# A change to a kernel

A Trainium2 kernel in raw Bass. Each change is traced through the code before it is run; then its result is given, and at the end why.

## The inputs

From the reference program:

~~~python
kernel_name = 'mk_seq_postln_d2_jaxref_r8_61a16f'
~~~

The reference program's inputs, by name, type and shape:

~~~text
L0_attn_hidden_states: float32 [4, 1024, 128]
L0_attn_Wq: float32 [128, 128]
L0_attn_Wk: float32 [128, 128]
L0_attn_Wv: float32 [128, 128]
L0_attn_conv_q: float32 [128, 4]
L0_attn_conv_k: float32 [128, 4]
L0_attn_conv_v: float32 [128, 4]
L0_attn_Wb: float32 [4, 128]
L0_attn_Wmix: float32 [4, 128]
L0_attn_norm_w: float32 [32]
L0_attn_Wo: float32 [128, 128]
L0_ffn_router_w: float32 [8, 128]
L0_ffn_w1: float32 [8, 256, 128]
L0_ffn_w2: float32 [8, 128, 256]
L1_attn_a_param: float32 [128]
L1_attn_w_in: float32 [8, 16, 16]
L1_attn_w_a: float32 [8, 16, 16]
L1_ffn_w1_w: float32 [512, 128]
L1_ffn_w1_s: float32 [512]
L1_ffn_w2_w: float32 [512, 128]
L1_ffn_w2_s: float32 [512]
L1_ffn_h1_w: float32 [512, 512]
L1_ffn_h1_s: float32 [512]
L1_ffn_h2_w: float32 [512, 512]
L1_ffn_h2_s: float32 [512]
L1_ffn_w3_w: float32 [128, 512]
L1_ffn_w3_s: float32 [128]
~~~

## The kernel

This version passes the check below. Parts that the changes do not touch are left out, as marked.

~~~python
from contextlib import ExitStack
import numpy as np
import concourse.bass as bass
import concourse.mybir as mybir
from concourse.alu_op_type import AluOpType as ALU
F32 = mybir.dt.float32
F32R = mybir.dt.float32r
U32 = mybir.dt.uint32
ACT = mybir.ActivationFunctionType
AX = mybir.AxisListType
B, L, D = 4, 1024, 128
NH, DK, C = 4, 32, 32
TOK = 128
NT = L // TOK
W = B * TOK
CN = TOK // C
CT = B * CN
NC = NT * CT
TAPS = 4
HALO = TAPS - 1
E, HID = 8, 256
# ... lines 22 to 29 left out
PIECES = ((0, 1), (2, 3), (4, 5), (6, 7), (8,), (9, 10), (11, 12, 13), (14, 15, 16), (17, 18))
# ... lines 31 to 39 left out
def build(nc, io):
    ctx = ExitStack()
    with ctx:
# ... lines 43 to 89 left out
        pk = sb("pk", [128, CT, NPACK, C])
# ... lines 91 to 97 left out
        tb = sb("tb", [128, B, CN, C])
        texp = sb("texp", [128, 2, B, NH, C])
        spread = sb("spread", [128, 8, NH, C])
        sexp = sb("sexp", [128, B, NH, DK])
        qpc = sb("qpc", [128, B, 2, C])
# ... lines 103 to 118 left out
        kkp = over("kkp", [128, 2 * CT, C], F32, at_fa)
        apm02 = over("apm", [128, C, C], F32, at_fa + 4096)
        apms = [apm02, over("apm1", [128, C, C], F32, at_wfl - 4 * WF + 8192), apm02, over("apm3", [128, C, C], F32, at_xth)]
        tpms = [over("tpm", [128, C, C], F32, at_fa + 8192), over("tpm3", [128, C, C], F32, at_xs)]
        ttps = [over("ttp", [128, 2 * CT, C], F32, at_fa + 12288), over("ttp3", [128, 2 * CT, C], F32, at_xth)]
# ... lines 124 to 127 left out
        pk1, pk2 = (over(n, [128, CT, NPACK, C], F32, at) for n, at in (("pk1", i1), ("pk2", at_fb)))
# ... lines 129 to 133 left out
        kspread = [[spread[:, :, :, :], texp[:, :, :, :, :].rearrange("p s b h c -> p (s b) h c")],
                   [gb[:, :, :].rearrange("p s (g h c) -> p (s g) h c", h=NH, c=C),
                    over("spread1", [128, 8, NH, C], F32, at_fb + 12288)[:, :, :, :]]]
# ... lines 137 to 216 left out
        def steps(half):
            return range(0, 16) if half == 0 else range(16, C - 1)
        def pack_slot(t):
            return 0 if t == 0 else 1 if t in (1, 3) else 2
        def schedule(eng, ramps, dense, tails):
# ... lines 222 to 230 left out
            with eng.Fori(3, NT - 2) as t:
                tails(t - 1, t, t + 1, t - 2)
                dense(t + 1, t + 2, t - 1)
            tails(NT - 3, NT - 2, NT - 1, NT - 4)
            dense(NT - 1, None, NT - 3)
            tails(NT - 2, NT - 1, None, NT - 3)
            dense(None, None, NT - 2)
            tails(NT - 1, None, None, NT - 2)
            dense(None, None, NT - 1)
            tails(None, None, None, NT - 1)
        @block.sync
        def _(sp):
# ... lines 243 to 260 left out
            def load_piece(p):
                need(sp, "ws_lo", max([q + 1 for q in range(p) if PIECE_BUF[q] == PIECE_BUF[p]], default=0))
                if p == 1:
                    sp.wait_ge(S["wtap_f"], 1)
                sp.dma_start(buf_of(p)[:, :], part_of(p, io["wm"], io["wf"])).then_inc(S[f"ws_in{PIECE_BUF[p]}"], 16)
# ... lines 266 to 276 left out
                need(sp, "pk_stored", 16 * (t - 1))
                sp.dma_start(io["pack"][:, t * CT + c0:(t + 1) * CT, :, :], pks[t][:, c0:, 1:, :])\
                    .then_inc(S["pk_stored"], 16)
            def store_tt(p):
                need(sp, "t_ready", p + 1)
                need(sp, "tt_stored", 16 * p)
                sp.dma_start(io["tt"][:, 2 * p * CT:2 * (p + 1) * CT, :], ttps[p // 3][:, :, :]).then_inc(S["tt_stored"], 16)
            sp.dma_start(wqkv[:, :, :], io["wqkv"]).then_inc(S["conv_in"], 16)
            sp.dma_start(conv[:, :, :, :], io["conv"]).then_inc(S["conv_in"], 16)
            load_xs(0)
            sp.dma_start(wsm[:, :, :], io["wsm"]).then_inc(S["w_in"], 16)
            sp.dma_start(vec[:, :], io["vec"]).then_inc(S["w_in"], 16)
            sp.dma_start(cst[:, :], io["cst"]).then_inc(S["cst_in"], 16)
            sp.dma_start(wr[:, :], io["wr"]).then_inc(S["fw_in"], 16)
            sp.dma_start(iota[:, :], io["iota"]).then_inc(S["fw_in"], 16)
            for p in PIECES[0]:
                load_piece(p)
            load_x(0)
            load_xs(1)
            for t in range(LEAD - 1):
                load_xs(t + 2)
                for p in PIECES[t + 1]:
                    load_piece(p)
                if t:
                    store_pack(t)
            load_piece(PIECES[LEAD][0])
            load_xs(LEAD + 1)
            store_pack(LEAD - 1)
            store_tt(0)
            def load_next(t):
                sp.wait_ge(S["tt_stored"], 16 * t)
                sp.wait_ge(S["pk_stored"], 16 * t)
                load_tile(t)
            def ramp1(a, s):
                load_piece(PIECES[s][1])
                for p in PIECES[s + 1][:2]:
                    load_piece(p)
                store_pack(s)
            def ramp2(a, s):
                load_xs(s + 1)
                load_next(a + 1)
                load_piece(PIECES[s][2])
                load_piece(PIECES[s + 1][0])
                store_tt(1)
                load_piece(PIECES[s + 1][1])
                store_pack(s)
            def ramp3(m, a, s):
                load_next(a + 1)
                store_pack(s)
            def dense(m, a, f, inv=0):
                if isinstance(m, int) and m == 0:
                    for p in PIECES[NT - 1][2:] + PIECES[NT]:
                        load_piece(p)
                if inv == 1:
                    store_tt(2)
                if inv == 5:
                    store_tt(3)
                    sp.wait_ge(S["tt_stored"], 64)
            def tails(f, m, a, l, inv=0):
                if a is not None and (not isinstance(a, int) or a < NT - 1):
                    if isinstance(a, int) and a == 3:
                        sp.wait_ge(S["tt_stored"], 48)
                    load_tile(a + 1)
                if l is not None:
                    store_out(l)
            schedule(sp, (ramp1, ramp2, ramp3), dense, tails)
            sp.wait_ge(*after("out_stored", 16 * NT))
        @block.tensor
        def _(pe):
            def mm(out, lhsT, rhs, start=True, stop=True, skip=False):
                return P.matmul(out, lhsT, rhs, start=start, stop=stop, skip_group_check=skip)
            def mm3(out, wh, wl, xh, xl, start=True, stop=True):
                mm(out, wh, xl, start=start, stop=False)
                mm(out, wl, xh, start=False, stop=False)
                return mm(out, wh, xh, start=False, stop=stop)
            def flat(ap):
                return ap.rearrange("p h c -> p (h c)")
            def beta(t):
                pe.wait_ge(S["xs_in"], 16 * t + 16)
                if t <= LEAD:
                    need(pe, "bt_ready", t)
                elif t != LEAD + 1:
                    need(pe, "gram_read", 2 * t)
                    if t == NT - 1:
                        pe.wait_ge(*after("gb_ready", E))
                mm(by_seq(bank[beta_bank(t)][:, :]), wsm[:, 0, :], xs[:, :, HALO:HALO + TOK]).then_inc(S["beta_proj"], 1)
            def project(t, m):
                pe.wait_ge(S["xt_ready"], t + 1)
                if (t, m) == (LEAD, 2):
                    pe.wait_ge(S["bt_ready"], LEAD + 1)
                elif t <= LEAD:
                    need(pe, "qkv_act", 3 * (t - 1) + m + 1)
                elif m < 2:
                    need(pe, "rs_ln", 2 * (t - 1) + m + 1)
                    if t == NT - 1:
                        pe.wait_ge(*after("gelu_done", 3 * E))
                elif t != LEAD + 1:
                    need(pe, "gram_read", 2 * (t - 1) + 1)
                    if t == NT - 1:
                        pe.wait_ge(*after("yg_ready", E))
                o = project_bank(t, m)
                xh, xl = xsh[x_slot(t)], xsl[x_slot(t)]
                for k in range(TAPS):
                    i = mm3(by_seq(bank[o][:, :]), wtaph[:, m, k, :], wtapl[:, m, k, :],
                            xh[:, :, k:k + TOK], xl[:, :, k:k + TOK], start=k == 0, stop=k == TAPS - 1)
                i.then_inc(S["qkv_proj"], 1)
            def squares(t):
                for m in range(2):
                    pe.wait_ge(S["sq_done"], 2 * t + m + 1)
                    if t > 1:
                        need(pe, "rs_ln", 2 * (t - 1) + m + 1)
                    mm(bank[squares_bank(t) + m][:, :], head_w, squ[slot(t)][m]).then_inc(S["ss_done"], 1)
            def gram(t, g):
                pe.wait_ge(S["kq_done"], 2 * t + 2)
                if t < 2:
                    pe.wait_ge(S["kexp_pool" if g else "kexp_done"], t + 1)
                else:
                    pe.wait_ge(S["kexp_done"], 2 * t + g - 1)
                need(pe, "gram_read", 2 * (t - 1) + g + 1)
                if t == 0:
                    pe.wait_ge(S["rs_ln"], 4)
                if t > LEAD + 1:
                    pe.wait_ge(*((S["bt_ready"], t + 1) if g else (S["qkv_act"], 3 * t + 3)))
                for c in range(8):
                    i = mm(bank[6 + g][:, c * 64:(c + 1) * 64], flat(kspread[slot(t)][g][:, c, :, :]),
                           flat(pks[t][:, g * 8 + c, SK:SQ + 1, :]))
                i.then_inc(S["gram_done"], 1)
            pe.wait_ge(S["w_in"], 32)
            pe.wait_ge(S["wtap_done"], 1)
            beta(0)
            for m in range(3):
                project(0, m)
            pe.wait_ge(S["cst_in"], 16)
            mm(bank[6][:, 0:D], vec[:, V_S3:V_S3 + 1].broadcast_to([128, 128]), ident).then_inc(S["s3_row"], 1)
            pe.wait_ge(S["s3_read"], 1)
            squares(0)
            beta(1)
            project(1, 0)
            project(1, 1)
            squares(1)
            project(1, 2)
            beta(2)
# ... lines 419 to 427 stand in the diff
                if t + 1 < LEAD:
                    beta(t + 1)
                    for m in range(3):
                        project(t + 1, m)
                else:
                    beta(t + 1)
                    project(t + 1, 0)
                    project(t + 1, 1)
                gram(t, 0)
                gram(t, 1)
            pe.wait_ge(S["s_zero"], 1)
            pe.wait_ge(S["fw_in"], 32)
            pe.wait_ge(S["qkv_act"], 3 * LEAD)
            pe.wait_ge(S["bt_ready"], LEAD)
            def mean_product(n, t, src, bk):
                pe.wait_ge(S["y" + n], t + 1)
                mm(bank[bk][:, :], mean_w, src[:, :]).then_inc(S["mu" + n], 1)
            def var_product(n, t, src, bk):
                pe.wait_ge(S["sq" + n], t + 1)
                mm(bank[bk][:, :], mean_w, src[:, :]).then_inc(S["var" + n], 1)
            def delta_wu(t, n):
                pe.wait_ge(S["texp_ready"], CN * t + n + 1)
                pe.wait_ge(S["pk_loaded"], 16 * t)
                pe.wait_ge(*after("wu_ready", CN * t + n))
                for b in range(B):
                    i = mm(bank[0][:, b * 64:(b + 1) * 64], flat(texp[:, n % 2, b, :, :]),
                           flat(pk[:, b * CN + n, SKT:SVT + 1, :]))
                i.then_inc(S["m2_done"], 1)
            def delta_attn(t, n):
                k = CN * t + n
                pe.wait_ge(*after("wu_ready", k + 1))
                pe.wait_ge(*after("qp_step", 2 * k))
                for b in range(B):
                    i = mm(bank[1][:, b * 64:(b + 1) * 64], flat(spread[:, 2 * b, :, :]),
                           flat(pk[:, b * CN + n, SATT:SKT + 1, :]))
                i.then_inc(S["m4_done"], 1)
                pe.wait_ge(*after("o_copied", k))
                for b in range(B):
                    mm(bank[2][:, b * 64:(b + 1) * 64], flat(spread[:, 2 * b + 1, :, :]),
# ... lines 467 to 482 left out
            def gate_rows(t, e):
                pe.wait_ge(*after("gt_ready", t + 1))
                pe.wait_ge(*after("gb_ready", E * t + e))
                mm(bank[7][:, :], sel[:, e:e + 1].broadcast_to([128, 128]), gtT[:, :]).then_inc(S["gbp_done"], 1)
            def down(t, e):
                pe.wait_ge(*after("lo0", E * t + e + 1))
                pe.wait_ge(*after("yg_ready", E * t + e))
                for c in range(HC):
                    if c == 1:
                        pe.wait_ge(*after("lo1", E * t + e + 1))
                    o, sh, sl = O_DN + (e * HC + c) * 128, high_slot(e) + c, low_slot(e) + c
                    i = mm3(bank[6][:, :], wmh[:, o:o + 128], wml[:, o:o + 128], fbh[:, sh, :], fbl[:, sl, :],
                            start=c == 0, stop=c == HC - 1)
                i.then_inc(S["dn_done"], 1)
            def mix_gate(a):
                pe.wait_ge(S["x_in"], 16 * a + 16)
                mm(by_seq(bank[3][:, :]), wsm[:, 1, :], xv).then_inc(S["mixl_done"], 1)
            def head_sums(a):
                pe.wait_ge(S["osq_done"], a + 1)
                pe.wait_ge(*after("o_copied", CN * a + CN))
                mm(bank[2][:, :], head_w, a2[:, :]).then_inc(S["oss_done"], 1)
            def attention_out(a):
                pe.wait_ge(S["og_done"], a + 1)
                mm(by_seq(bank[3][:, :]), centre_w[:, :], xv, stop=False)
                mm(bank[3][:, :], wsm[:, 2, :], a3[:, :], start=False).then_inc(S["wo_done"], 1)
            def attention_var(a):
                pe.wait_ge(S["ors_done"], 2 * a + 2)
                var_product("1", a, a2, 2)
            def lru_gates(m):
                pe.wait_ge(S["x2"], m + 1)
                mm(bank[0][:, :], wsm[:, 3, :], x2[:, :]).then_inc(S["lru_proj"], 1)
                mm(bank[1][:, :], wsm[:, 4, :], x2[:, :]).then_inc(S["lru_proj"], 1)
            def router(a):
                pe.wait_ge(S["x1_hi"], 2 * a + 1)
                for b in range(B):
                    i = mm(bank[2][:, b * E:(b + 1) * E], x1[:, b * TOK:(b + 1) * TOK], wr[:, :])
                i.then_inc(S["r_done"], 1)
            def gate_turn(a):
                pe.wait_ge(S["gate_ready"], a + 1)
                for b in range(B):
# ... lines 523 to 548 stand in the diff
                pe.wait_ge(S["wo_cen"], 1)
                pe.wait_ge(S["cen_ready"], 1)
                head_sums(a)
                squares(s)
                project(s, 2)
                attention_out(a)
                attention_var(a)
                gram(s, 0)
                router(a)
                gram(s, 1)
                gate_turn(a)
            def ramp3(m, a, s):
                head_sums(a)
                var_product("2", m, m2, 1)
                project(s, 0)
                project(s, 1)
                attention_out(a)
                lru_gates(m)
                squares(s)
                attention_var(a)
                project(s, 2)
                beta(s)
                router(a)
                pe.wait_ge(S["lru_t"], 2 * m + 2)
                mean_product("3", m, m1, 0)
                gram(s, 0)
                gram(s, 1)
                gate_turn(a)
                var_product("3", m, m2, 1)
                pe.wait_ge(*after("d3", m + 1))
                pe.wait_ge(*after("rs3", 2 * m + 1))
            def dense(m, a, f, inv=0):
                if a is not None:
                    pe.wait_ge(*after("lg_ready", a))
                    if isinstance(m, int) and m == 0:
                        pe.wait_ge(S["qkv_act"], 3 * (LEAD + 2))
                        pe.wait_ge(S["bt_ready"], LEAD + 2)
                    delta_wu(a, 0)
                if isinstance(m, int) and m in (0, 1):
                    pe.wait_ge(S["ws_lo"], WM // PIECE)
                    pe.wait_ge(S["rs_ln"], 2 * (LEAD + 2 + m))
                for e in range(E):
                    if m is not None:
                        up(m, e)
                        if isinstance(m, int) and m in (0, 1) and e == 0:
# ... lines 594 to 638 left out
            def tails(f, m, a, l, inv=0):
                if f is not None:
                    last = f + 2 if m is not None else NT
                    if isinstance(f, int) and f == 0:
# ... lines 643 to 697 left out
        def _(act):
# ... lines 699 to 702 left out
            def heads_in(t, m):
# ... lines 704 to 706 left out
                if t == NT - 1 and m == 0:
# ... lines 708 to 718 left out
            def beta_in(t):
                act.wait_ge(S["beta_proj"], t + 1)
                need(act, "beta_tmp", last_in(slot, t) + 1)
                if t == NT - 1:
                    act.wait_ge(*after("d2", 1))
                A.activation(btanh[slot(t)], bank[beta_bank(t)][:, :], ACT.Tanh, scale=0.5).then_inc(S["bt_ready"], 1)
# ... lines 725 to 745 left out
            beta_in(0)
            heads_in(1, 0)
            heads_in(1, 1)
            beta_in(1)
# ... lines 750 to 759 left out
            for t in range(2, LEAD):
                for m in range(3):
                    heads_in(t, m)
                beta_in(t)
# ... lines 764 to 774 left out
            def rstd_exp(n, t, dst):
                act.wait_ge(*after("rs" + n, 2 * t + 1) if n in "34" else (S["rs" + n], 2 * t + 1))
                A.activation(dst[:, :], dst[:, :], ACT.Exp, scale=-0.5).then_inc(S["rs" + n], 1)
            def mix_tanh(a):
                act.wait_ge(S["mixl_done"], a + 1)
                act.wait_ge(*after("x1", a))
                A.activation(a4[:, :], bank[3][:, :], ACT.Tanh, scale=0.5).then_inc(S["mix_act"], 1)
            def head_squares(a):
                act.wait_ge(*after("o_ready", a + 1))
                A.activation(a2[:, :], a1[:, :], ACT.Square).then_inc(S["osq_done"], 1)
            def head_ln(a):
                act.wait_ge(S["oss_done"], a + 1)
                A.activation(a5[:, :], bank[2][:, :], ACT.Ln, scale=1.0 / DK, bias=eps).then_inc(S["ors_done"], 1)
            def head_exp(a):
                act.wait_ge(S["ors_done"], 2 * a + 1)
                A.activation(a5[:, :], a5[:, :], ACT.Exp, scale=-0.5).then_inc(S["ors_done"], 1)
            def attention_square(a):
                act.wait_ge(S["wo_done"], a + 1)
                A.activation(a2[:, :], bank[3][:, :], ACT.Square).then_inc(S["sq1"], 1)
            def lru_tanh(m):
                act.wait_ge(S["x2"], m + 1)
                act.wait_ge(S["lru_proj"], 2 * m + 1)
                A.activation(m1[:, :], bank[0][:, :], ACT.Tanh, scale=0.5).then_inc(S["lru_t"], 1)
                act.wait_ge(S["lru_proj"], 2 * m + 2)
                A.activation(m2[:, :], bank[1][:, :], ACT.Tanh, scale=0.5).then_inc(S["lru_t"], 1)
            def lru_decay(m):
                if isinstance(m, int) and m == 0:
                    act.wait_ge(S["ws_lo"], NPIECE)
                    act.wait_ge(S["sp_step"], SP_STEPS)
                act.wait_ge(S["lru_t"], 2 * m + 2)
                A.activation(m4[:, :], m2[:, :], ACT.Exp, scale=spv[:, 11:12], bias=spv[:, 11:12])\
                    .then_inc(S["lru_a"], 1)
                A.activation(m3[:, :], m2[:, :], ACT.Exp, scale=spv[:, 10:11], bias=spv[:, 10:11])\
                    .then_inc(S["lru_a"], 1)
            def lru_root(m):
                act.wait_ge(S["lru_m"], m + 1)
                A.activation(m4[:, :], m4[:, :], ACT.Ln, scale=-1.0).then_inc(S["lru_l"], 1)
                act.wait_ge(S["lru_l"], m + 1)
                A.activation(m4[:, :], m4[:, :], ACT.Exp, scale=0.5).then_inc(S["lru_mult"], 1)
            def gate_tanh(a):
# ... lines 815 to 823 stand in the diff
                key_spread(s, 0)
                key_spread(s, 1)
                heads_in(s, 2)
                mix_tanh(a)
                heads_in(s + 1, 0)
                beta_in(s + 1)
            def ramp2(a, s):
                head_squares(a)
                heads_in(s, 1)
                A.preload_act_table_set(LN_EXP)
                head_ln(a)
                head_exp(a)
                norms_ln(s)
                norms_exp(s)
                attention_square(a)
                key_spread(s, 0)
                rstd_ln("1", a, 2, a4)
                rstd_exp("1", a, a4)
                A.preload_act_table_set(SILU)
                heads_in(s, 2)
                key_spread(s, 1)
                gate_tanh(a)
            def ramp3(m, a, s):
                head_squares(a)
                square("2", m, m1, m2)
                A.preload_act_table_set(LN_EXP)
                head_ln(a)
                rstd_ln("2", m, 1, m3)
                head_exp(a)
                rstd_exp("2", m, m3)
                heads_in(s, 0)
                heads_in(s, 1)
                lru_tanh(m)
                attention_square(a)
                A.preload_act_table_set(LN_EXP)
                lru_decay(m)
                rstd_ln("1", a, 2, a4)
                rstd_exp("1", a, a4)
                lru_root(m)
                norms_ln(s)
# ... lines 864 to 868 left out
                beta_in(s)
# ... lines 870 to 873 left out
            def dense(m, a, f, inv=0):
                for e in range(E):
                    if m is not None:
# ... lines 877 to 884 left out
                        if e == 0 and isinstance(m, int) and m in (0, 1):
                            act.wait_ge(S["gram_done"], 2 * (LEAD + 2 + m))
                        if e == 1 and isinstance(m, int) and m in (0, 1):
# ... lines 888 to 924 left out
            def tails(f, m, a, l, inv=0):
                F_, M_, A_, L_ = f is not None, m is not None, a is not None, l is not None
                if F_:
                    A.preload_act_table_set(SILU)
                    act.wait_ge(*after("yg_ready", E * (f + 2 if M_ else NT) - 1))
# ... lines 930 to 932 left out
                if F_:
                    act.wait_ge(*after("yg_ready", E * (f + 2 if M_ else NT)))
# ... lines 935 to 985 left out
        def _(pool):
# ... lines 987 to 989 left out
            def solve(p, rows):
                apm, tpm = apms[p], tpms[p // 3]
                for j in rows:
                    n, k, done = C - 1 - j, j + 1, (C - 1) * p + j
                    if j == 0:
                        pool.wait_ge(S["inv_in"], p + 1)
                        pool.wait_ge(S["tinit"], 2 * p + 2)
                    need(pool, "t_step", done)
                    m = tmp[:, 0:n * k].rearrange("p (i k) -> p i k", i=n)
                    a = rep(apm[:, j, j + 1:C].rearrange("p (i o) -> p i o", o=1), 2, k)
                    r = rep(tpm[:, j:j + 1, 0:k], 1, n)
                    G.tensor_tensor(m, a, r, ALU.mult).then_inc(S["t_mul"], 1)
                    pool.wait_ge(S["t_mul"], done + 1)
                    o = tpm[:, j + 1:C, 0:k]
                    G.tensor_tensor(o, o, m, ALU.subtract).then_inc(S["t_step"], 1)
            def solve_init(p):
                tpm = tpms[p // 3]
                if p == 3:
                    pool.wait_ge(S["ws_lo"], NPIECE)
                    pool.wait_ge(S["qkv_proj"], 3 * NT)
                else:
                    need(pool, "t_turned", p)
                G.memset(tpm[:, :, :], 0.0).then_inc(S["tinit"], 1)
                pool.wait_ge(S["tinit"], 2 * p + 1)
                G.memset(tpm[:, :, :].rearrange("p i k -> p (i k)")[:, 0:C * C:C + 1], 1.0).then_inc(S["tinit"], 1)
            solve_init(0)
            for t in range(2):
                pool.wait_ge(S["kq_done"], 2 * t + 2)
                G.tensor_tensor(kspread[slot(t)][1], rep(pks[t][:, 8:16, SK:SK + 1, :], 2, NH), heads(8), ALU.mult)\
                    .then_inc(S["kexp_pool"], 1)
            solve(0, range(C - 1))
            def t_spread(a, n):
                if isinstance(a, int) and a == 0:
                    pool.wait_ge(S["gram_done"], 2 * LEAD - 2)
                    pool.wait_ge(S["t_ready"], 1)
                    src = ttps[0][:, 0:CT, :].rearrange("p (b n) c -> p b n c", b=B)
                else:
                    pool.wait_ge(S["tb_in"], 16 * a)
                    src = tb
                pool.wait_ge(*after("m2_done", CN * a + max(n - 1, 0)))
                G.tensor_tensor(texp[:, n % 2, :, :, :], rep(src[:, :, n:n + 1, :], 2, NH), heads(B), ALU.mult)\
                    .then_inc(S["texp_ready"], 1)
            def ramp1(a, s):
                t_spread(a, 0)
                t_spread(a, 1)
                solve_init(1)
                solve(1, range(5))
                t_spread(a, 2)
                solve(1, range(5, 11))
                t_spread(a, 3)
                solve(1, range(11, C - 1))
# ... lines 1041 to 1052 stand in the diff
                        k = E * m + e
                        pool.wait_ge(S["hi1"], k + 1)
                        sh, sl = high_slot(e) + 1, low_slot(e) + 1
                        G.tensor_tensor(fbl[:, sl, :], hf[:, 1, :], f32(fbh[:, sh, :]), ALU.subtract)\
                            .then_inc(S["lo1"], 1)
                        if e:
                            pool.wait_ge(*after("yg_ready", k))
                            if e == 1:
                                pool.wait_ge(*after("d2", m))
                            else:
                                pool.wait_ge(*after("acc_ready", (E - 1) * m + e - 1))
                            G.tensor_tensor(acc[:, :], (x1 if e == 1 else acc)[:, :], yg[:, (e - 1) % 2, :], ALU.add)\
                                .then_inc(S["acc_ready"], 1)
                    if a is not None and e in (1, 3):
# ... lines 1067 to 1074 stand in the diff
                        solve(3, range(11 + e, 12 + e))
                    if inv == 5 and e < E - 1:
                        solve(3, range(24 + e, 25 + e))
            def tails(f, m, a, l, inv=0):
                if f is not None:
                    for c in range(FC):
                        pool.wait_ge(S["glu_hi"], FC * f + c + 1)
                        G.tensor_tensor(fal[:, c, :], hf[:, c % 2, :], f32(fah[:, c, :]), ALU.subtract)\
                            .then_inc(S["fa_ready"], 1)
                    for o in range(FC):
                        pool.wait_ge(S["h1_hi"], FC * f + o + 1)
                        G.tensor_tensor(fbl[:, o, :], hf[:, o % 2, :], f32(fbh[:, o, :]), ALU.subtract)\
                            .then_inc(S["fb_ready"], 1)
                if a is not None and (not isinstance(a, int) or a < NT - 1):
                    t_spread(a + 1, 0)
                    t_spread(a + 1, 1)
                if f is not None:
                    for o in range(FC):
                        pool.wait_ge(S["h2_hi"], FC * f + o + 1)
                        G.tensor_tensor(fal[:, o, :], hf[:, o % 2, :], f32(fah[:, o, :]), ALU.subtract)\
                            .then_inc(S["f2_ready"], 1)
                if inv == 2:
                    solve(3, range(5, 11))
                if inv == 4:
                    solve(3, range(18, 24))
            schedule(pool, (ramp1, ramp2, ramp3), dense, tails)
        @block.vector
        def _(dve):
            tt, ts, stt = V.tensor_tensor, V.tensor_scalar, V.scalar_tensor_tensor
            dve.wait_ge(S["conv_in"], 32)
            tt(wtap[:, :, :, :], rep(wqkv[:, :, :].rearrange("p m (o n) -> p m o n", o=1), 2, TAPS),
               conv[:, :, :, :], ALU.mult).then_inc(S["wtap_f"], 1)
            dve.wait_ge(S["wtap_hi"], 1)
            tt(wtapl[:, :, :, :], wtap[:, :, :, :], f32(wtaph[:, :, :, :]), ALU.subtract).then_inc(S["wtap_done"], 1)
            def split_x(t):
                x = x_slot(t)
                dve.wait_ge(S["xs_in"], 16 * t + 16)
                need(dve, "qkv_proj", 3 * last_in(x_slot, t) + 3)
                V.tensor_copy(xsh[x][:, :, :], xs[:, :, :]).then_inc(S["xt_hi"], 1)
                dve.wait_ge(S["xt_hi"], t + 1)
                tt(xsl[x][:, :, :], xs[:, :, :], f32(xsh[x][:, :, :]), ALU.subtract).then_inc(S["xt_ready"], 1)
# ... lines 1116 to 1128 left out
            def beta_rows(t):
# ... lines 1130 to 1133 left out
                ts(beta_tok[:, t * CT:(t + 1) * CT], btran[s][:, 0:W:C], 0.5, 0.5, ALU.mult, ALU.add)\
                    .then_inc(S["beta_tok_done"], 1)
            def gram_rows(t, g):
# ... lines 1137 to 1144 left out
                tt(kkp[:, c0:c0 + 8, :], bk[:, :, 0, :],
                   rep(beta_tok[:, t * CT + g * 8:t * CT + g * 8 + 8].rearrange("p (c o) -> p c o", o=1), 2, C),
# ... lines 1147 to 1152 left out
            def solve_out(p):
                ttp = ttps[p // 3]
                dve.wait_ge(S["t_step"], (C - 1) * (p + 1))
                if p:
                    dve.wait_ge(S["tt_stored"], 16 * p)
                    dve.wait_ge(S["texp_ready"], CN)
                V.transpose(ttp[:, :, :].rearrange("p c i -> p i c"), tpms[p // 3][:, :, :]).then_inc(S["t_turned"], 1)
                dve.wait_ge(S["t_turned"], p + 1)
                tt(ttp[:, :, :], ttp[:, :, :],
                   rep(beta_tok[:, 2 * p * CT:2 * (p + 1) * CT].rearrange("p (c o) -> p c o", o=1), 2, C), ALU.mult)\
                    .then_inc(S["t_ready"], 1)
# ... lines 1164 to 1169 left out
            def split_pieces(pieces):
                for p in pieces:
                    dve.wait_ge(*loaded(p))
                    if p in CENTRED:
                        w = buf_of(p)[:, :].rearrange("p (g o) -> p g o", o=D)
                        if p == NM:
                            tt(w, w, rep(s3row[:, :].rearrange("p (g o) -> p g o", g=1), 1, FC), ALU.mult)\
                                .then_inc(S["w3_scaled"], 1)
                            dve.wait_ge(S["w3_scaled"], 1)
                        i = CENTRED.index(p)
                        centre_rows(w, wsum[:, 4 * i:4 * i + 4], "ws", i + 1)
                        dve.wait_ge(S["ws_cen"], i + 1)
                    V.tensor_copy(high_of(p), buf_of(p)[:, :]).then_inc(S["ws_hi"], 1)
                    dve.wait_ge(S["ws_hi"], p + 1)
                    tt(low_of(p), buf_of(p)[:, :], f32(high_of(p)), ALU.subtract).then_inc(S["ws_lo"], 1)
# ... lines 1185 to 1207 left out
            split_x(0)
# ... lines 1209 to 1218 left out
            split_x(1)
# ... lines 1220 to 1222 left out
            split_x(2)
            split_pieces(PIECES[0][:1])
# ... lines 1225 to 1227 left out
            split_pieces(PIECES[0][1:2])
# ... lines 1229 to 1234 left out
            split_x(3)
            split_pieces(PIECES[1][:2])
            for t in range(2, LEAD):
# ... lines 1238 to 1241 left out
                if t + 2 <= LEAD:
                    split_x(t + 2)
                beta_rows(t)
                if t == LEAD - 1:
                    solve_out(0)
                split_pieces(PIECES[t])
                gram_rows(t, 0)
                gram_rows(t, 1)
            split_x(LEAD + 1)
# ... lines 1251 to 1347 left out
                ts(gw[:, :, 1], gw[:, :, 0], -0.5, 0.5, ALU.mult, ALU.add).then_inc(S["tk6"], 1)
                dve.wait_ge(S["tk6"], 2 * a + 1)
                ts(gw[:, :, 0], gw[:, :, 0], 0.5, 0.5, ALU.mult, ALU.add).then_inc(S["tk6"], 1)
                dve.wait_ge(S["tk6"], 2 * a + 2)
                dve.wait_ge(S["tk5"], a + 1)
                for s in range(2):
                    i = tt(gt2[:, :, s, :], gt2[:, :, s, :], rep(gw[:, :, s:s + 1], 2, E), ALU.mult)
                i.then_inc(S["tk7"], 1)
                dve.wait_ge(S["tk7"], a + 1)
                tt(gate[:, :, :], gt2[:, :, 0, :], gt2[:, :, 1, :], ALU.add).then_inc(S["gate_ready"], 1)
            def gate_rows(a):
                dve.wait_ge(S["gtp_done"], a + 1)
                V.tensor_copy(gtT[0:E, :], bank[3][0:E, :]).then_inc(S["gt_hi"], 1)
                dve.wait_ge(S["gt_hi"], a + 1)
                tt(gtT[32:32 + E, :], bank[3][0:E, :], f32(gtT[0:E, :]), ALU.subtract).then_inc(S["gt_ready"], 1)
            def ramp1(a, s):
                delta_spread(a, 0)
                beta_rows(s)
                delta_qp(a, 0)
                delta_out(a, 0)
                delta_spread(a, 1)
                split_pieces(PIECES[s][:1])
                unit_rows(s)
                delta_qp(a, 1)
                delta_out(a, 1)
                delta_spread(a, 2)
                delta_qp(a, 2)
                delta_out(a, 2)
                delta_spread(a, 3)
                split_pieces(PIECES[s][1:])
                delta_qp(a, 3)
                gram_rows(s, 0)
                delta_out(a, 3)
                mix(a)
                mix_end(a)
                value_rows(s)
                gram_rows(s, 1)
            def ramp2(a, s):
                solve_in(2)
                split_pieces(PIECES[s][:2])
# ... lines 1388 to 1394 stand in the diff
                gram_rows(s, 0)
# ... lines 1396 to 1403 stand in the diff
                split_pieces(PIECES[NT])
                softplus_log()
                lru_input(m)
                attention_norm(a)
                lru_scan(m)
                unit_rows(s)
                top_two(a)
                centre("3", m, m1, 0)
                gate_weights(a)
                value_rows(s)
                beta_rows(s)
                gram_rows(s, 0)
                gate_rows(a)
                gram_rows(s, 1)
            def dense(m, a, f, inv=0):
# ... lines 1419 to 1426 stand in the diff
                    if m is not None:
                        k = E * m + e
                        sh, sl = high_slot(e), low_slot(e)
                        dve.wait_ge(*after("gelu_done", 3 * k + 2))
                        dve.wait_ge(*after("dn_done", E * m + max(e - 1, 0)))
                        if e == 0 and isinstance(m, int) and m in (0, 1):
                            dve.wait_ge(S["pk_half"], 16 * (m + 1))
                        tt(fbl[:, sl, :], hf[:, 0, :], f32(fbh[:, sh, :]), ALU.subtract).then_inc(S["lo0"], 1)
                        dve.wait_ge(*after("gelu_done", 3 * k + 3))
                        V.tensor_copy(fbh[:, sh + 1, :], hf[:, 1, :]).then_inc(S["hi1"], 1)
                    if m is not None and e == E - 1:
                        gated(m, e - 1)
                    if a is not None:
                        (delta_out if e % 2 else delta_qp)(a, e // 2)
                    if e == 0 and f is not None:
                        dve.wait_ge(*after("w3_done", f + 1))
                        dve.wait_ge(*after("out_stored", 16 * f))
                        tt(f1[:, :], bank[6][:, :], x3[:, :], ALU.add).then_inc(S["d4"], 1)
                    if e == 0:
                        x = m - 1 if m is not None else f + 1 if f is not None else NT
                        if not isinstance(x, int) or 0 <= x < NT:
                            if f is not None:
                                dve.wait_ge(*after("d4", f + 1))
                            scale("3", x, m1, m3, x3).then_inc(S["x3_hi"], 1)
                            dve.wait_ge(S["x3_hi"], 2 * x + 1)
                            V.tensor_copy(x3h[:, :], x3[:, :]).then_inc(S["x3_hi"], 1)
                            dve.wait_ge(S["x3_hi"], 2 * x + 2)
                            tt(x3l[:, :], x3[:, :], f32(x3h[:, :]), ALU.subtract).then_inc(S["x3_ready"], 1)
                    if m is not None and 0 < e < E - 1:
                        gated(m, e - 1)
                    if a is not None and e % 2 and e < E - 1:
                        delta_spread(a, e // 2 + 1)
                if a is not None:
                    mix(a)
                if m is not None:
                    gated(m, E - 1)
                if a is not None:
                    mix_end(a)
                if m is not None:
# ... lines 1466 to 1468 left out
                if inv == 5:
                    solve_out(3)
            def tails(f, m, a, l, inv=0):
                F_, M_, A_, L_ = f is not None, m is not None, a is not None, l is not None
                def glu(c):
# ... lines 1474 to 1476 left out
                    if c == 0 and isinstance(f, int) and f == 0:
                        dve.wait_ge(S["tt_stored"], 48)
                    if c == 0:
                        dve.wait_ge(*after("lo1", E * (f + 2 if M_ else NT)))
# ... lines 1481 to 1528 left out
def _layout(a):
# ... lines 1530 to 1533 left out
    xh = np.stack([xp[b, t * TOK:t * TOK + TOK + HALO].T for t in range(NT) for b in range(B)], axis=1)
# ... lines 1535 to 1574 left out
def program(nc, ins):
    io = {n: nc.dram_tensor(f"in_{n}", v.shape, F32, kind="ExternalInput").ap() for n, v in ins.items()}
    io["out"] = nc.dram_tensor("out_0", (128, NT * W), F32, kind="ExternalOutput").ap()
    io["pack"] = nc.dram_tensor("pack", (128, NC, NPACK - 1, C), F32, kind="Internal").ap()
    io["tt"] = nc.dram_tensor("tt", (128, NC, C), F32, kind="Internal").ap()
    build(nc, io)
def kernel(**inputs):
# ... lines 1582 to 1588 left out
    return out.reshape(128, NT, B, TOK).transpose(2, 1, 3, 0).reshape(B, L, D)
~~~

## The check

Each version is built for the chip and then run in the instruction-level simulator with its race detector on. The run must end, and the outputs must be finite and agree with the reference within bounds. A version can fail by a data race, a semaphore race, a deadlock, NaN or inf, wrong values, a read of memory that it has not written, or a refusal by the build. The simulator fills memory that was never written with NaN and refuses most reads of bytes that still belong to an earlier tile. The race detector takes semaphore waits and drains, with what follows from them, as order. Queue order serves between TensorE's matmuls and transposes, except in the row-tile case below; on another engine it does not order a compute instruction's write after an earlier compute instruction's read, whatever the distance. It also counts as data races, when nothing orders them, two engines on one PSUM bank and 32-partition quadrant, reads included; two matmuls from different row tiles of one tiling mode into one bank and quadrant; and two Pool instructions in which different Q7 cores both read or both write the same 16 partitions, the cores being counted from each operand's start partition. A wait on an engine's compute instruction covers its earlier compute instructions. Most reads of SBUF or PSUM bytes last written under another tensor's name are refused, padding included.

## Change 1, to the kernel above

~~~diff
--- before.py
+++ after.py
@@ -419,9 +419,9 @@
             project(2, 0)
             gram(0, 0)
             gram(0, 1)
-            project(2, 1)
             gram(1, 0)
             gram(1, 1)
+            project(2, 1)
             project(2, 2)
             for t in range(2, LEAD):
                 squares(t)
@@ -523,26 +523,26 @@
                     i = mm(bank[3][0:E, b * TOK:(b + 1) * TOK], gate[:, b, :], ident)
                 i.then_inc(S["gtp_done"], 1)
             def ramp1(a, s):
+                project(s, 2)
                 pe.wait_ge(S["qkv_act"], 3 * LEAD + 2)
                 delta_wu(a, 0)
                 squares(s)
                 delta_attn(a, 0)
                 delta_state(a, 0)
                 delta_wu(a, 1)
-                project(s, 2)
+                project(s + 1, 0)
                 delta_attn(a, 1)
                 delta_state(a, 1)
                 delta_wu(a, 2)
-                project(s + 1, 0)
+                gram(s, 0)
                 delta_attn(a, 2)
                 delta_state(a, 2)
                 delta_wu(a, 3)
-                gram(s, 0)
+                gram(s, 1)
                 delta_attn(a, 3)
                 delta_state(a, 3)
                 pe.wait_ge(S["qkv_act"], 3 * LEAD + 3)
                 mix_gate(a)
-                gram(s, 1)
                 beta(s + 1)
                 project(s + 1, 1)
             def ramp2(a, s):
@@ -815,9 +815,9 @@
                 act.wait_ge(S["tk3"], a + 1)
                 A.activation(gw[:, :, 0], gw[:, :, 1], ACT.Tanh, scale=0.5).then_inc(S["th_done"], 1)
             def ramp1(a, s):
+                beta_in(s)
                 heads_in(s, 0)
                 heads_in(s, 1)
-                beta_in(s)
                 A.preload_act_table_set(LN_EXP)
                 norms_ln(s)
                 norms_exp(s)
@@ -1041,12 +1041,10 @@
             def ramp2(a, s):
                 t_spread(a + 1, 0)
                 t_spread(a + 1, 1)
-                solve_init(2)
-                solve(2, range(10))
             def ramp3(m, a, s):
                 t_spread(a + 1, 0)
                 t_spread(a + 1, 1)
-                solve(2, range(17, C - 1))
+                solve(2, range(12, C - 1))
             def dense(m, a, f, inv=0):
                 for e in range(E):
                     if m is not None:
@@ -1067,8 +1065,10 @@
                         t_spread(a, e // 2 + 2)
                     if inv == 1 and e == 0:
                         solve_init(3)
-                    if isinstance(m, int) and m == 0 and e < E - 1:
-                        solve(2, range(10 + e, 11 + e))
+                    if isinstance(m, int) and m == 0 and e == 1:
+                        solve_init(2)
+                    if isinstance(m, int) and m == 0 and 0 < e < E - 1:
+                        solve(2, range(2 * e - 2, 2 * e))
                     if inv == 1 and e >= 3:
                         solve(3, range(e - 3, e - 2))
                     if inv == 3 and e < E - 1:
@@ -1388,7 +1388,6 @@
                 head_scale(a)
                 unit_rows(s)
                 beta_rows(s)
-                solve_out(1)
                 attention_norm(a)
                 top_two(a)
                 value_rows(s)
@@ -1396,8 +1395,6 @@
                 gate_weights(a)
                 gram_rows(s, 1)
                 gate_rows(a)
-                split_x(s + 1)
-                split_pieces(PIECES[s][2:])
             def ramp3(m, a, s):
                 head_scale(a)
                 scale("2", m, m1, m3, x2).then_inc(S["x2"], 1)
@@ -1419,8 +1416,13 @@
                 if a is not None:
                     delta_spread(a, 0)
                 for e in range(E):
-                    if isinstance(m, int) and m == 0 and e in (2, 4, 6):
-                        split_pieces(PIECES[NT - 1][e // 2 - 1:e // 2])
+                    if isinstance(m, int) and m == 0 and e == 1:
+                        solve_out(1)
+                    if isinstance(m, int) and m == 0 and e == 3:
+                        split_x(NT - 1)
+                    if isinstance(m, int) and m == 0 and e in (2, 4, 5, 6):
+                        p = (2, 4, 5, 6).index(e)
+                        split_pieces((PIECES[NT - 2][2:] + PIECES[NT - 1])[p:p + 1])
                     if inv == 1 and e == 2:
                         solve_out(2)
                         solve_in(3)
~~~

### Trace

1. The hunks in diff order.
 - PE prologue: `project(2, 1)` moves behind `gram(1, 0)` and `gram(1, 1)`; touches project bank, banks 6 and 7, `qkv_proj`, `gram_done`.
 - PE `ramp1`: `project(s, 2)`, `project(s + 1, 0)`, `gram(s, 0)`, `gram(s, 1)` each move earlier; banks 3, 4, 6, 7.
 - ACT `ramp1`: `beta_in(s)` moves before `heads_in(s, 0)`; `btanh`, `bt_ready`.
 - Pool `ramp2`/`ramp3`: `solve_init(2)` and `solve(2, range(10))` leave `ramp2`; `ramp3` does rows 12 to 30 instead of 17 to 30; `tpm`, `tmp`, `t_mul`, `t_step`, `tinit`.
 - Pool `dense`, m = 0: `solve_init(2)` at e = 1, two rows of solve 2 per e for e = 1..6.
 - DVE `ramp2`: `solve_out(1)`, `split_x(s + 1)` and `split_pieces(PIECES[s][2:])` leave; `t_turned`, `t_ready`, `xt_ready`, `ws_lo`.
 - DVE `dense`, m = 0: `solve_out(1)` at e = 1, `split_x(NT - 1)` at e = 3, four pieces at e = 2, 4, 5, 6.

2. Which tiles do the ramps carry? NT = 1024 // 128 = 8. DVE `ramp3` splits `PIECES[NT]`, and old `ramp2` ran `split_x(s + 1)` while the new code runs `split_x(NT - 1)`; the two are the same tile if s = 6 in `ramp2`. The new `PIECES[NT - 2][2:]` also equals the removed `PIECES[s][2:]` at s = 6. So `ramp1` has s = 5, `ramp2` s = 6, `ramp3` s = 7, and LEAD = 5. `PIECES[6]` is (11, 12, 13), `PIECES[7]` is (14, 15, 16).

3. Does `dense` with m = 0 lie between `ramp2` and `ramp3`? Lines 222 to 230 are left out. The old Pool rows settle it: `ramp2` did rows 0..9, `dense` m = 0 did 10..16, `ramp3` did 17..30. `need(pool, "t_step", done)` numbers rows in order, with done = 31·2 + j, so a queue that met row 17 before row 10 would wait for itself. The order is `ramp2`, dense(m = 0), `ramp3`.

4. Pool rows after the change. e = 1 gives range(0, 2), e = 2 gives (2, 4), e = 4 gives (6, 8), e = 6 gives (10, 12). `ramp3` continues at 12 and ends at 30. All 31 rows are met once, in order, and `t_step` reaches 93. `solve_init(2)` at e = 1 stands ahead of row 0 in the same trip, and its two memsets give `tinit` 5 and 6, which row 0's `wait_ge(S["tinit"], 2 * p + 2)` = 6 wants. Counts close.

5. `solve_init(2)` does `need(pool, "t_turned", 2)`. The second `t_turned` comes from `solve_out(1)`, now at DVE dense e = 1. Pool waits there for DVE. Does Pool owe DVE anything before that? `solve_out(1)` waits `t_step` >= 62, and solve 1 is finished on Pool in `ramp1`: range(5), (5, 11), (11, 31). It also waits `tt_stored` >= 16 (`store_tt(0)`, before the ramps) and `texp_ready` >= 4. None depends on Pool's dense, so this edge has no cycle of its own.

6. Who else consumes `solve_out(1)`? It gives `t_ready` its second increment. On SP, `store_tt(1)` does `need(sp, "t_ready", p + 1)`, that is 2. Its place in SP's `ramp2` is not altered:
 `load_piece(PIECES[s][2])`, `load_piece(PIECES[s + 1][0])`, `store_tt(1)`, `load_piece(PIECES[s + 1][1])`, `store_pack(s)`.
 SP is one instruction stream, and its semaphore waits hold everything after them. So piece 15's load and `store_pack(6)` cannot be issued until DVE has reached `solve_out(1)`.

7. Suspicion: does DVE, between its `ramp2` and `solve_out(1)` at e = 1 of dense(m = 0), wait for anything SP issues after `store_tt(1)`? The e = 0 trip runs first and contains, for m in (0, 1):
 `dve.wait_ge(S["pk_half"], 16 * (m + 1))`.
 For m = 0 that is `pk_half` >= 16, in front of the first `fbl` write. `if isinstance(m, int) and m == 0 and e == 1: solve_out(1)` comes one trip later on the same queue.

8. Who raises `pk_half`? The incrementing line is not printed; lines 266 to 276 are left out, and they end inside `store_pack`, whose printed tail stores only `pks[t][:, c0:, 1:, :]` from a chunk `c0`. A count of 16 is a DMA's completion. `pack_slot(t)` is 2 for tiles 2, 4, 5, 6, 7, and `pk2` is laid over `at_fb`, a region that by its name is the feed-forward `fb` buffers that `lo0` writes. So the wait keeps `fbl` from overwriting the packed half before it is stored. ACT at e = 0 of m = 0 waits `gram_done` >= 2·(LEAD + 2) = 14, the grams of tile 6; m = 1 waits 16, tile 7. Threshold 16 for m = 0 therefore pairs with tile 6 and threshold 32 with tile 7: the first halves of `store_pack(6)` and `store_pack(7)`. `store_pack(6)` is the last call in SP's `ramp2`.

9. The cycle with numbers. SP stops at `store_tt(1)` with `t_ready` = 1, wanting 2. DVE finishes `ramp2` (nothing left in its printed lines needs piece 15 or the store), enters dense(m = 0), and at e = 0 stops at `pk_half` = 0, wanting 16. `pk_half` needs `store_pack(6)`, behind SP's stop; `t_ready` = 2 needs e = 1, behind DVE's stop. Before the change `solve_out(1)` sat in DVE `ramp2`, ahead of this wait, so SP could go on. Could the half be issued earlier than `store_pack(6)`? No printed SP call ahead of `store_tt(1)` deals with tile 6's pack; the calls are `load_xs`, `load_next` and `load_piece`. The unprinted increment is the only gap in the chain.

10. A second link to the same stop: the load of piece 15 also stands before `store_pack(6)`. It needs `ws_lo` for the last piece in its buffer. Piece 13 is now split at e = 2. If pieces alternate between two buffers, this load too waits for a trip after e = 0; `PIECE_BUF` is not printed, so this stays only possible.

11. PE prologue. `project(2, 1)` waits `qkv_act` >= 3·1 + 2 = 5; the grams wait `kq_done` 4 for tile 1 and the two reads of tile 0's gram. Nothing printed in those grams needs tile 2's projection. PSUM writes from TensorE land in issue order by the Trainium skill's page on PSUM, so the move alone raises no bank question between matmuls.

12. PE `ramp1`. `project(5, 2)` waits `bt_ready` >= 6, that is `beta_in(5)`. ACT now runs `beta_in(s)` first, and its `beta_proj` 6 comes from `beta(5)` in the PE prologue loop. That closes. `gram(5, 0)` now precedes `delta_attn(0, 2)`; it wants `kexp_done` 9 and `gram_read` 9. DVE's `gram_rows(4, ·)` is in its prologue, and `key_spread(5, ·)` follows the norms on ACT. `gram(5, 1)` wants `gram_read` 10, also tile 4, so it does not wait for DVE's late `gram_rows(5, 0)`. No cycle here in the printed lines.

13. `split_x(7)` at e = 3 precedes `ramp3`, where PE's `project(7, 0)` waits `xt_ready` >= 8, so the count survives. SP's `load_xs(7)` stands before `store_tt(1)`. This place closes.

14. Weighing. The SP and DVE cycle of steps 6 to 9 is met on every schedule, as both waits stand in fixed queue order; it comes before any effect of the moved splits. The forecast is a run that stops with SP at `store_tt(1)` and DVE at `pk_half`, and the other engines behind them. The residual doubt is the unprinted `pk_half` increment.

Verdict before the run: it deadlocks (chance of passing: 6 in 100).

### Result

The version deadlocked.

~~~text
DeadlockException: Deadlock detected!
simulate(): machine quiescent with 12 timeline(s) still parked — deadlock:
  Core 0: DVE waits for SP, SP waits for DVE.
  The program has branches, so an instruction said to be still to come may never run.
  Core 0: DVE is stuck at I-6835 (TensorTensor, kernel.py:1436): pk_half (Sem104) is 0 and must be >= 16. SP I-237 (DMACopy, kernel.py:274) would add 16, but comes 4 instructions after I-230, where SP is stuck; 1 more instruction would add to it.
  Core 0: SP is stuck at I-230 (EventSemaphore, just before kernel.py:283): t_ready (Sem152) is 1 and must be >= 2. DVE I-6846 (TensorTensor, kernel.py:1161) would add 1, but comes 6 instructions after I-6835, where DVE is stuck; 2 more instructions would add to it.
  Core 0: ACT is stuck at I-4159 (Activation, kernel.py:883): lo0 (Sem192) is 1 and must be >= 2. DVE I-6835 (TensorTensor, kernel.py:1436) wou
~~~

## Trying a fix

Step 9 found it: SP holds at `t_ready` 1 of 2, DVE at `pk_half` 0 of 16. `store_pack(s)` must pass `store_tt(1)` and, by step 10's likely buffer wait, piece 15's load too. Reordering SP keeps `solve_out(1)` in its new trip.

~~~diff
--- before.py
+++ after.py
@@ -318,7 +318,7 @@
                 load_piece(PIECES[s][2])
                 load_piece(PIECES[s + 1][0])
+                store_pack(s)
                 store_tt(1)
                 load_piece(PIECES[s + 1][1])
-                store_pack(s)
             def ramp3(m, a, s):
                 load_next(a + 1)
~~~

Tile 6's pack is finished by DVE's `ramp2`, so its store can raise `pk_half` before e = 0 needs it. `store_tt(1)` then follows e = 1, and the load of piece 15 follows the split of 13 at e = 2. With two weight buffers, pieces 16 and 17 follow the splits at e = 4 and 5. Left-out waits in `store_pack`, or a race hidden behind the stop, remain the risk; a pass is likely. Chance of passing: 82 in 100.

The patched version passed the check.

The run confirms that the three reordered SP calls end the stop, and no further fault showed; the patched version was not run on a chip. The patch cures the fault and keeps every move of the change. It gives up issuing `store_tt(1)` and piece 15's load ahead of the pack's store. That the load had to move too rests on the left-out `PIECE_BUF` and was not run alone.

## Why change 1 failed

The rule comes from the code: each queue issues in fixed order, and a blocking wait holds all behind it, so a producer may not move behind a wait whose release the consumer's queue issues only after its own wait for that producer. In the first kernel `solve_out(1)` in DVE's `ramp2` protected these lines. A chip would hang too, since the same instruction streams hold the same waits; the Trainium skill's page on debugging hangs names unsatisfiable waits as a cause. Not run there.

The trace in hindsight. The forecast was right. Steps 6 to 9 decided it: the unchanged place of `store_tt(1)`, and the `pk_half` wait one trip before `solve_out(1)`.

Step 8 rested on left-out lines for the increment of `pk_half`; the message settles that, naming a DMACopy on SP behind the stop and one more instruction that adds, which fits two halves.

Step 10's second link, through piece 15, stays open: `PIECE_BUF` is not printed and that link alone was not run. The patched version avoids it, since piece 15 is now loaded after `store_pack(s)`. The moves on PE and ACT in steps 11 and 12 are in the patched version as well, which passed as a whole.

To carry over. When a producer moves later on one queue, find the wait for its increment on the other queue, list what that queue issues behind this wait, and check whether the producer's queue now waits for any of it, directly or through a third queue, before reaching the producer's new place.
